# A change to a kernel

A Trainium2 kernel in raw Bass. Each change is traced through the code before it is run; then its result is given, and at the end why.

## The inputs

From the reference program:

~~~python
kernel_name = 'mk_xattn_ffn_d1_seqx_r8_7d4d0a'
~~~

The reference program's inputs, by name, type and shape:

~~~text
x: float32 [32, 128, 128]
ctx_1024: float32 [32, 128, 128]
L0_xattn_W_qkv: float32 [128, 3072]
L0_xattn_W_out: float32 [1024, 128]
L0_xattn_b_out: float32 [128]
L0_ffn_Wg: float32 [16, 128]
L0_ffn_bg: float32 [16]
L0_ffn_Wgu: float32 [16, 128, 256]
L0_ffn_bgu: float32 [16, 256]
L0_ffn_Wd: float32 [16, 128, 128]
L0_ffn_bd: float32 [16, 128]
~~~

## The kernel

This version passes the check below. Parts that the changes do not touch are left out, as marked.

~~~python
from contextlib import ExitStack
import concourse.bass as bass
from concourse import mybir
F32 = mybir.dt.float32
F16 = mybir.dt.float16
I32 = mybir.dt.int32
U32 = mybir.dt.uint32
ALU = mybir.AluOpType
ACT = mybir.ActivationFunctionType
AX = mybir.AxisListType
P = 128
HI, LO = 0, 1
# ... lines 13 to 18 left out
def xattn_moe_kernel(nc, x, ctx, W_qkv, W_out, b_out, Wg, bg, Wgu, bgu, Wd, bd, out):
    NB, S, D = x.shape
# ... lines 21 to 24 left out
    PAIRS = NB // 2
    QUADS = NH // 4
    STEPS = 2 * QUADS
# ... lines 28 to 30 left out
    ROW = P + 2
# ... lines 32 to 37 left out
    NBUF = 12
# ... lines 39 to 48 left out
    with es:
# ... lines 50 to 69 left out
        bgu_sb = sb("bgu_sb", [P, 32])
        bd_sb = sb("bd_sb", [P, 16])
        bgu_half = sb("bgu_half", [P, 2, 2, 16], F16)
        bd_half = sb("bd_half", [P, 2, 16], F16)
# ... lines 74 to 80 left out
        scale_to = sb("scale_to", [P, 8])
# ... lines 82 to 131 left out
        payload = sb("payload", [P, 2, 2, 2, ROW])
# ... lines 133 to 141 left out
        blank = z[:, :, :, :].rearrange("p a b c -> p (a b c)")[:, 0:4 * ROW].rearrange("p (k w) -> p k w", k=4)
# ... lines 143 to 149 left out
        experts_row = sb("experts_row", [1, 6 * GROUPS])
        packing = sb("packing", [1, GROUPS])
# ... lines 152 to 160 stand in the diff
        x1_ok stat2 stat2_agg rstd2_ok under2_ok shift2_ok y_ok yhalf ylow yT_mm lg_mm rank_mm
        best_ok best_at_ok choice_ok onehot_ok chosen_ok egap_ok
# ... lines 163 to 165 left out
        sum_ok fin_ok fin_sent""".split()
        s = {n: sem("s_" + n) for n in names}
        block_in = [sem(f"s_block_in{i}") for i in range(NBUF)]
# ... lines 169 to 175 left out
        def wait(eng, name, value):
            if not isinstance(value, int) or value > 0:
# ... lines 178 to 185 stand in the diff
            return not isinstance(q, int) or 0 <= q < PAIRS
        USES = {"YT": -2, "LG": -2, "V0": 1, "V1": 1, "RANK": -2, "PREP": 2, "V2": 1, "V3": 1}
        ORDER = list(USES)
        def misc_before(p, item):
            if not isinstance(p, int):
                return p * len(ORDER) + (misc_before(2, item) - 2 * len(ORDER))
            before = [(pp, it) for pp in range(p) for it in ORDER]
            before += [(p, it) for it in ORDER[:ORDER.index(item)]]
            return 6 + sum(0 <= pp + USES[it] < PAIRS for pp, it in before)
# ... lines 195 to 201 left out
        def qk_item(par, t, half):
            which, blk = (t % 4) // 2, 4 * (t // 4) + 2 * (t % 2)
            if which == 0:
                return q_nat[:, par, blk // 2, half, :, :]
            return keys[:, par, half, blk:blk + 2, :]
        def by_two(m):
            return 0 < m // STEPS < PAIRS - 1
# ... lines 209 to 214 left out
        def over_pairs(eng, body):
            for p in range(PAIRS):
                for r in range(STEPS):
                    body(p, p % 2, r)
        STAGES = 5
        def block_live(q, lag):
            return 0 <= q - lag < BPAIRS
        def over_blocks(eng, body):
# ... lines 223 to 241 stand in the diff
            return 16 * sum(tiles(v) for v in range(q % NZ, q + 1, NZ))
        def wait_sent(eng, q):
            if q >= 0:
                eng.wait_ge(z_sent[q % NZ], sent(q))
        halves = payload[:, :, :, :, 0:P].bitcast(F16)
        rows_in = stage[:, 0:NBUF * 2 * ROW].rearrange("p (b t w) -> p b t w", b=NBUF, t=2)
# ... lines 248 to 259 left out
        LAST_GROUPS = [(4 * g, 4) for g in range(NB // 4 - 1)] + [(NB - 4, 2), (NB - 2, 2)]
        gu_stage = stage[:, :].rearrange("p (e f c) -> p c e f", e=NE, c=2)
# ... lines 262 to 268 stand in the diff
        block = es.enter_context(nc.Block())
        DEEP = 4
# ... lines 271 to 275 left out
        def _(sp):
# ... lines 277 to 283 left out
            for h in range(2):
                for c in range(2):
                    for i in range(2):
                        at = 3 * INNER + (2 * h + c) * 256
                        sp.dma_start(stage[64 * i:64 * i + 64, at:at + 256].rearrange("d (j n) -> d j n", j=2),
                                     by_head[h, c, :, i].rearrange("j d n -> d j n")).then_inc(s["in_wo"], 16)
            sp.dma_start(x_sb[:, 4:NB, :], x[4:NB].rearrange("b t d -> t b d")).then_inc(in_x[1], 16)
            sp.wait_ge(s["w_lo"], 3)
            sp.dma_start(stage[:, 0:NE * D].rearrange("f (e n) -> f e n", e=NE),
                         Wd.rearrange("e f n -> f e n")).then_inc(s["in_wd"], 16)
            def clear(c):
# ... lines 295 to 297 left out
                sp.dma_start(sorted_rows[:, c * CHUNK:(c + 1) * CHUNK, :].rearrange("e (p k) w -> p e (k w)", k=DEEP),
                             blank[:, :, :].rearrange("p k w -> p (k w)").unsqueeze(1).to_broadcast([P, NE, DEEP * ROW])
# ... lines 300 to 315 left out
            for q in range(1, PAIRS):
                for g in range(2):
                    move_q(q, g)
                if q in SPREAD_AFTER:
                    first, k = SPREAD_AFTER[q]
                    sp.wait_ge(s["absmax"], first + 2)
                    sp.dma_start(magnitudes[k - 1], largest[:, first:first + 2]).then_inc(s["magnitudes_out"], 16)
                    sp.wait_ge(s["magnitudes_out"], 16 * k)
                    sp.dma_start(all_largest[:, k - 1, :], magnitudes[k - 1:k].rearrange("o p c -> o (p c)").to_broadcast([P, 2 * P])
                                 ).then_inc(s["magnitudes_in"], 16)
                if q in CLEARED_AFTER:
                    clear(CLEARED_AFTER.index(q) + 1)
                if q == 6:
                    sp.wait_ge(s["wo_lo"], 1)
                    sp.wait_ge(s["d_lo"], 8)
                    sp.dma_start(stage[:, :].rearrange("h (e n) -> h e n", e=NE),
                                 Wgu.rearrange("e h n -> h e n")).then_inc(s["in_wgu"], 16)
# ... lines 333 to 339 stand in the diff
                                 bgu_half[:, half, c, :]).then_inc(s["bias_out"], 16)
                sp.dma_start(bias_d_rows[half].rearrange("(k f) -> k f", f=16), bd_half[:, half, :]).then_inc(s["bias_out"], 16)
            sp.wait_ge(s["bias_out"], 16 * 6)
            sp.wait_ge(s["bias_zero"], 2)
            for half in range(2):
                sp.dma_start(bias_gu[half:half + 1].rearrange("o e (c f) -> o e c f", c=2),
                             bias_gu_rows[half:half + 1].rearrange("o c (e f) -> o e c f", e=NE)).then_inc(s["bias_in"], 16)
                sp.dma_start(bias_d[half:half + 1].rearrange("o e f -> o (e f)"), bias_d_rows[half:half + 1]).then_inc(s["bias_in"], 16)
# ... lines 348 to 351 left out
            sp.wait_ge(scattered[0], 64 * ((EARLY + 1) // 2))
            sp.wait_ge(scattered[1], 64 * (EARLY // 2))
# ... lines 354 to 360 stand in the diff
                            sp.wait_ge(scattered[par], 64 * (PAIRS // 2))
                    both = sp.value_load(block_starts[0:1, q:q + 1], min_val=0, max_val=2048 * 2048 - 1)
                    wait_sent(sp, q - NBUF)
                    n = P if tiles(q) == 2 else HALF
                    for t, at in enumerate((both % 2048, both // 2048)):
                        place = nc.s_assert_within(at, 0, NE * ROOM // HALF, skip_runtime_bounds_check_because="the table holds no other") * HALF
# ... lines 367 to 378 left out
        def _(act):
            for c in range(4):
                act.dma_start(ctx_sb[:, 8 * c:8 * c + 8, :], ctx[8 * c:8 * c + 8].rearrange("b t d -> t b d")).then_inc(in_ctx[c], 16)
            act.dma_start(bout_bc[:, :], b_out.rearrange("(o d) -> o d", o=1).broadcast_to([P, D])).then_inc(s["in_small"], 16)
            act.dma_start(bg_bc[:, :], bg.rearrange("(o d) -> o d", o=1).broadcast_to([P, NE])).then_inc(s["in_small"], 16)
            act.dma_start(wg_nat[:, :], Wg).then_inc(s["in_small"], 16)
            act.dma_start(bgu_sb[:, :], bgu.rearrange("e (k f) -> (e k) f", k=8)).then_inc(s["in_small"], 16)
            act.dma_start(bd_sb[:, :], bd.rearrange("e (k f) -> (e k) f", k=8)).then_inc(s["in_small"], 16)
            act.wait_ge(s["zeroed"], 6)
            nc.scalar.activation(spare[:, :], zeros[:, 0:1], ACT.Copy)
            def scale_ctx(q):
                wait(act, "prep_mm", q)
                nc.scalar.activation(xhat[:, 1, :, :], ctx_sb[:, bass.ds(q * 2, 2), :], ACT.Copy,
                                     scale=scale_to[:, 1:2]).then_inc(s["ctx_ok"], 1)
            act.wait_ge(s["scales"], 1)
            for c in range(2):
                third = slice(c * INNER, (c + 1) * INNER)
                nc.scalar.activation(w_qkv[:, HI, third], stage[:, third], ACT.Copy, scale=scale_to[:, 0:1]).then_inc(s["w_hi"], 1)
                act.wait_ge(s["w_hi"], c + 1)
                nc.scalar.activation(stage[:, third], stage[:, third], ACT.Copy, scale=scale_to[:, 0:1]).then_inc(s["w_scaled"], 1)
            act.wait_ge(s["scales"], 2)
            scale_ctx(0)
            act.wait_ge(s["v_scaled"], 1)
            nc.scalar.activation(w_qkv[:, HI, 2 * INNER:3 * INNER], stage[:, 2 * INNER:3 * INNER], ACT.Copy).then_inc(s["w_hi"], 1)
# ... lines 403 to 436 left out
            nc.scalar.activation(w_out[:, HI].rearrange("p b n -> p (b n)"), stage[:, 3 * INNER:4096], ACT.Copy,
                                 scale=scale_to[:, 2:3]).then_inc(s["wo_hi"], 1)
            act.wait_ge(s["wo_hi"], 1)
            nc.scalar.activation(stage[:, 3 * INNER:4096], stage[:, 3 * INNER:4096], ACT.Copy,
                                 scale=scale_to[:, 2:3]).then_inc(s["wo_scaled"], 1)
            def weights_high(p, r):
                k = d_chunk(p, r)
                if k is not None:
                    two = slice(2 * k, 2 * k + 2)
# ... lines 446 to 453 stand in the diff
            def step(p, par, r):
                n = p * STEPS + r
# ... lines 456 to 460 left out
                if live(p, r, 1):
                    b = (r + 1) % 2
                    wait(act, "qmax_ok", n)
                    nc.scalar.activation(nbias[:, b, :], qmax[:, b, :], ACT.Copy, scale=bias_scale).then_inc(s["nbias_ok"], 1)
                    wait(act, "nbias_ok", n)
                    wait(act, "pt_mm", n - 2)
                    for k in range(4):
                        last = nc.scalar.activation(probs[:, b, k, :], score_bank[b][:, k * P:(k + 1) * P],
                                                    ACT.Exp, bias=nbias[:, b, k:k + 1], scale=exp_scale)
                    last.then_inc(s["exp_ok"], 1)
                if r == (3 if p >= PAIRS else 5) and pair_live(p - 2):
                    wait(act, "best_ok", p * 2 - 2)
                    wait(act, "wgt2_ok", p - 2)
                    for j in range(2):
                        nc.scalar.activation(egap[:, j:j + 1], best[:, j, 0:1], ACT.Exp, bias=best[:, j, 1:2],
                                             scale=-1.0).then_inc(s["egap_ok"], 1)
# ... lines 477 to 486 left out
                if r == 7 and pair_live(p - 1):
# ... lines 488 to 491 left out
                    for j in range(2):
                        nc.scalar.activation(y[:, j, :], x_sb[:, p * 2 - 2 + j, :], ACT.Identity, bias=shift2[:, j:j + 1],
                                             scale=rstd2[:, j:j + 1]).then_inc(s["y_ok"], 1)
# ... lines 495 to 498 left out
                    wait(act, "yT_mm", p - 1)
                    nc.scalar.activation(yT[:, :], misc_bank[:, 0:256], ACT.Copy).then_inc(s["misc_free"], 1)
# ... lines 501 to 507 stand in the diff
                    n = tiles(q - 5)
# ... lines 509 to 514 stand in the diff
                    n = tiles(q)
                    nc.scalar.activation(bT[:, u % 2, 0:n].rearrange("p a b c -> p (a b c)"), t_bank(q)[:, 0:n * 256],
                                         ACT.Copy).then_inc(s["t_ok"], 1)
                if block_live(q, 3):
                    wait(act, "ht_mm", q - 2)
                    wait(act, "d_mm", q - 4)
                    n = tiles(q - 3) * P
                    nc.scalar.activation(hT[:, (u + 1) % 2, HI, 0:n], ht_bank(q - 3)[:, 0:n], ACT.Copy).then_inc(s["ht_hi"], 1)
                if block_live(q, 1):
                    wait(act, "gate_ok", q)
# ... lines 525 to 531 stand in the diff
            act.wait_ge(s["fin_sent"], 16 * len(LAST_GROUPS))
        @block.gpsimd
        def _(pool):
# ... lines 535 to 547 left out
            nc.gpsimd.memset(v[:, :, LO, :, :, DH:VW], 0.0).then_inc(s["ones_v"], 1)
# ... lines 549 to 553 left out
            def normal_rows(q):
                wait(pool, "rstd_ok", q + 1)
                wait(pool, "prep_mm", q)
                for j in range(2):
                    nc.gpsimd.tensor_scalar(xhat[:, 0, j, :], x_sb[:, q * 2 + j, :], mv[:, j, 0:1], rstd[:, j:j + 1],
                                            ALU.subtract, ALU.mult).then_inc(s["xhat_ok"], 1)
            def row_shift2(q):
                nc.gpsimd.tensor_tensor(under2[:, :], zeros[:, 0:2], mv2[:, :, 0], ALU.subtract).then_inc(s["under2_ok"], 1)
# ... lines 562 to 577 left out
            nc.gpsimd.memset(blank[:, :, P + 1:ROW].bitcast(I32), NOWHERE).then_inc(s["blank_ok"], 1)
# ... lines 579 to 586 left out
            nc.gpsimd.tensor_scalar(stage[:, 2 * INNER:3 * INNER], stage[:, 2 * INNER:3 * INNER], scale_to[:, 0:1], None,
                                    ALU.mult).then_inc(s["v_scaled"], 1)
            for c in range(3):
                third = slice(c * INNER, (c + 1) * INNER)
                pool.wait_ge(s["w_hi"], c + 1)
                if c < 2:
                    pool.wait_ge(s["w_scaled"], c + 1)
                nc.gpsimd.tensor_tensor(w_qkv[:, LO, third], stage[:, third], w_qkv[:, HI, third], ALU.subtract).then_inc(s["w_lo"], 1)
            def split_qk(q, par, t):
# ... lines 596 to 605 left out
                nc.gpsimd.tensor_tensor(qk_item(par, t, LO), each, qk_item(par, t, HI), ALU.subtract).then_inc(s["qk_split"], 1)
            inverse_root("stat_agg", 4, mv, var_eps, rstd, "rstd_ok", 2)
            normal_rows(1)
            pool.wait_ge(s["in_small"], 16 * 5)
            add_b_out(0)
            add_b_out(1)
            nc.gpsimd.memset(bias_gu[:, :, :], 0.0).then_inc(s["bias_zero"], 1)
            nc.gpsimd.memset(bias_d[:, :, :], 0.0).then_inc(s["bias_zero"], 1)
            b_up = bgu_sb[:, :].rearrange("p (f c) -> p f c", c=2)[:, :, 1]
            nc.gpsimd.tensor_scalar(b_up, b_up, 1.0, None, ALU.add).then_inc(s["bias_zero"], 1)
# ... lines 616 to 624 left out
            def scatter(q, rows, choices=(0, 1)):
# ... lines 626 to 630 left out
                for j in rows:
                    for c in choices:
# ... lines 633 to 638 stand in the diff
                return p * 2 + (adds_before(2) - 4)
            def step(p, par, r):
                adds = adds_before(p) + (r > 0 and pair_live(p + 2))
                if pair_live(p + 1) and r in VIA:
                    split_qk(p + 1, 1 - par, r)
                if r == 0 and pair_live(p + 2):
                    adds = adds + 1
                    inverse_root("stat_agg", p * 2 + 6, mv, var_eps, rstd, "rstd_ok", adds)
                if r == 1 and pair_live(p + 2):
                    normal_rows(p + 2)
                if r == 4 and pair_live(p + 2):
                    add_b_out(p + 2)
                if (p, r) == (0, 4):
                    pool.wait_ge(s["wo_hi"], 1)
# ... lines 653 to 658 stand in the diff
                    adds = adds + 1
                    inverse_root("stat2_agg", p * 2, mv2, var_eps2, rstd2, "rstd2_ok", adds)
                    row_shift2(p - 1)
                if r == 7 and pair_live(p - 1) and p < PAIRS:
                    for j in range(2):
                        wait(pool, "yhalf", p * 2 - 1 + j)
                        nc.gpsimd.tensor_tensor(halves[:, 1 - par, j, :, P:2 * P], y[:, j, :].unsqueeze(1).to_broadcast([P, 2, P]),
                                                halves[:, 1 - par, j, :, 0:P], ALU.subtract).then_inc(s["ylow"], 1)
                if r == (3 if p >= PAIRS else 6) and pair_live(p - 2):
                    denominators(p - 2)
                if r == 4 and p >= PAIRS:
                    finish_rows(p - 2)
                if (p, r) == (PAIRS + 1, 5):
                    scatter(p - 2, (0, 1))
                if (p, r) == (PAIRS, 6):
                    scatter(p - 2, (0,), (1,))
                    scatter(p - 2, (1,))
                if p <= PAIRS and pair_live(p - 3):
                    if r == 0:
                        finish_rows(p - 3)
                    if p == PAIRS and r == 1:
                        scatter(p - 3, (0, 1))
                    elif p < PAIRS and r in (1, 2, 4, 5):
                        scatter(p - 3, (r // 4,), ((r + 2) % 3,))
            over_pairs(pool, step)
            def send(q, u, i):
                if block_live(q, 5):
                    for t in range(tiles(q - 5)):
                        wait(pool, "z_ok", q * 2 - 9 + t if tiles(q - 5) == 2 else q * 2 - 8)
                        to = rows_in[:, (q - 5) % NBUF, t, P + 1:ROW].bitcast(U32)
                        nc.gpsimd.indirect_dma_start(
# ... lines 690 to 696 stand in the diff
            def link(ins):
                count[0] += 1
                ins.then_inc(s["setup"], 1)
                dve.wait_ge(s["setup"], count[0])
            def place_of(ins):
                count[0] += 1
                ins.then_inc(s["setup"], 1)
# ... lines 704 to 719 left out
            def prep_low(q, par, bank=misc_bank):
                wait(dve, "prep_hi", q + 1)
                nc.vector.tensor_tensor(xT[:, par, LO, :], bank[:, :], xT[:, par, HI, :], ALU.subtract).then_inc(s["misc_free"], 1)
            def v_low(q, par, k, bank=misc_bank):
                wait(dve, "v_hi", q * 4 + k + 1)
                heads = slice(8 * (k % 2), 8 * (k % 2) + 8)
                nc.vector.tensor_tensor(v[:, par, LO, k // 2, heads, 0:DH], bank[:, :].rearrange("p (h d) -> p h d", h=8),
                                        v[:, par, HI, k // 2, heads, 0:DH], ALU.subtract).then_inc(s["misc_free"], 1)
# ... lines 728 to 730 left out
            def first_scale(bank, k, at):
                dve.wait_ge(s["spread_mm"], k + 1)
                at_top = bank[:, at + P + 1:at + P + 2]
                link(nc.vector.tensor_scalar(at_top, bank[:, at + P:at + P + 1], TINY, 1.0 / TOP, ALU.max, ALU.mult))
                link(nc.vector.tensor_copy(scale_from[:, k:k + 1], at_top))
                nc.vector.reciprocal(scale_to[:, k:k + 1], at_top).then_inc(s["scales"], 1)
# ... lines 737 to 782 left out
            def first_low(t):
                dve.wait_ge(s["first_high"], t + 1)
                nc.vector.tensor_tensor(qk_item(0, t, LO), first_bank[t % 4][:, :].rearrange("p (i n) -> p i n", i=2),
                                        qk_item(0, t, HI), ALU.subtract).then_inc(s["first_split"], 1)
            dve.wait_ge(s["wgT_mm"], 1)
            nc.vector.tensor_copy(wg_T[:, :], out_bank[:, 0:NE]).then_inc(s["wgT_ok"], 1)
            prep_low(0, 0)
            dve.wait_ge(s["in_wo"], 16 * 8)
# ... lines 791 to 794 left out
            for t in range(4, 8):
# ... lines 796 to 799 left out
                if t == 6:
                    first_scale(out_bank, 2, 2 * P)
                    nc.vector.tensor_tensor(fac[:, 3:4], out_bank[:, 3 * P + 1:3 * P + 2], fac[:, 1:2], ALU.mult).then_inc(s["fac_out"], 1)
            def with_bias(a, k):
                dve.wait_ge(s["magnitudes_in"], 16 * k)
                link(nc.vector.tensor_reduce(top[:, a:a + 1], all_largest[:, k - 1, :], AX.X, ALU.max))
# ... lines 806 to 815 stand in the diff
            def weight_scales(p, r):
                if (p, r) == (1, 4):
# ... lines 818 to 828 stand in the diff
                    part_magnitude(stage[:, (r - 4) * 512:(r - 3) * 512])
                if (p, r) == (1, 0):
                    dve.wait_ge(s["part_max"], 11)
                    magnitude(3, part_largest[:, 7:11])
                    magnitude(4, bd_sb[:, :])
                k = d_chunk(p, r)
                if k is not None:
                    two = slice(2 * k, 2 * k + 2)
                    dve.wait_ge(s["d_hi"], k + 1)
                    nc.vector.scalar_tensor_tensor(out=w_d[:, LO, two], in0=d_stage[:, two], scalar=scale_to[:, 3:4], in1=w_d[:, HI, two],
                                                   op0=ALU.mult, op1=ALU.subtract).then_inc(s["d_lo"], 1)
                if 7 <= p < 11 and r in (1, 5):
                    dve.wait_ge(s["in_wgu"], 16)
                    at = 2 * (p - 7) + r // 4
                    part_magnitude(stage[:, at * 512:(at + 1) * 512])
                if (p, r) == (11, 0):
                    dve.wait_ge(s["part_max"], 19)
# ... lines 846 to 856 stand in the diff
                after = next_place[:, EARLY % 2, :]
                dve.wait_ge(s["setup"], count[0])
                dve.wait_ge(s["next_ok"], EARLY)
                link(nc.vector.scalar_tensor_tensor(out=blocks_i[:, :], in0=expert_no[:, :], scalar=-float(ROOM), in1=after,
                                                    op0=ALU.mult, op1=ALU.add))
                link(nc.vector.tensor_scalar(blocks_i[:, :], blocks_i[:, :], 7, None, ALU.logical_shift_right))
                link(nc.vector.tensor_copy(whole, blocks_i[:, :]))
                link(nc.vector.tensor_tensor_scan(upto[:, 0:NE], ones_row[:, 0:NE], whole, 0.0, ALU.mult, ALU.add))
                place_of(nc.vector.tensor_scalar(capped[:, 1:NE + 1], upto[:, 0:NE], float(2 * FIRST), None, ALU.min))
                link(nc.vector.tensor_scalar(passed[:, 0:NE], upto[:, 0:NE], part_no[:, :], None, ALU.is_le))
                place_of(nc.vector.tensor_tensor(used[:, :], capped[:, 1:NE + 1], capped[:, 0:NE], ALU.subtract))
                place_of(nc.vector.tensor_reduce(table_f[:, 0:1], passed[:, 0:NE], AX.X, ALU.add))
                link(nc.vector.tensor_tensor(weight[:, 0:NE], passed[:, 0:NE], whole, ALU.mult))
                place_of(nc.vector.scalar_tensor_tensor(out=base, in0=table_f[:, 0:1], scalar=float(ROOM // P), in1=part_no[:, :],
                                                        op0=ALU.mult, op1=ALU.add))
                link(nc.vector.tensor_reduce(place, weight[:, 0:NE], AX.X, ALU.add))
                nc.vector.tensor_tensor(table_f[:, 1:2], base, place, ALU.subtract).then_inc(s["table_cols"], 1)
            def make_tables(table, blocks, groups):
                n = blocks.stop - blocks.start
                starts = table[0:1, P:P + 2 * n].rearrange("o (b t) -> o b t", t=2)
                link(nc.vector.tensor_scalar(first_starts[:, blocks], starts[:, :, 0], 2.0, None, ALU.mult))
                nc.vector.scalar_tensor_tensor(out=block_starts[:, blocks], in0=starts[:, :, 1], scalar=4096.0, in1=first_starts[:, blocks],
                                               op0=ALU.mult, op1=ALU.add).then_inc(s["table_ok"], 1)
                link(nc.vector.tensor_copy(experts_row[:, 2 * blocks.start:2 * blocks.stop], table[0:1, 0:2 * n]))
                six = experts_row[:, :].rearrange("o (g k) -> o g k", k=6)[:, groups]
                link(nc.vector.tensor_copy(packing[:, groups], six[:, :, 5]))
                for k in (4, 3, 2, 1):
                    link(nc.vector.scalar_tensor_tensor(out=packing[:, groups], in0=packing[:, groups], scalar=float(NE), in1=six[:, :, k],
# ... lines 885 to 892 left out
            def other_blocks():
                dve.wait_ge(s["misc_free"], misc_before(PAIRS + 2, "V0"))
# ... lines 895 to 899 left out
                dve.wait_ge(s["setup"], counted - 1)
# ... lines 901 to 905 left out
                dve.wait_ge(s["setup"], added)
                first_left = place_of(nc.vector.tensor_scalar(left, wholes, -1.0, float(4 * WHOLE), ALU.mult, ALU.add))
                place_of(nc.vector.tensor_tensor(is_whole, last_whole, wholes, ALU.is_lt))
                dve.wait_ge(s["setup"], first_left)
# ... lines 910 to 912 left out
            def other_places():
# ... lines 914 to 918 left out
                dve.wait_ge(s["setup"], weighed)
                place_of(nc.vector.tensor_reduce(place, weight, AX.X, ALU.add))
                dve.wait_ge(s["setup"], reached)
                chosen = place_of(nc.vector.scalar_tensor_tensor(out=remaining, in0=expert_no[:, :], scalar=expert, in1=used[:, :],
                                                                 op0=ALU.is_equal, op1=ALU.mult))
                dve.wait_ge(s["setup"], based)
                link(nc.vector.scalar_tensor_tensor(out=base, in0=whole[:, 0:1], scalar=is_half, in1=base, op0=ALU.mult, op1=ALU.add))
                dve.wait_ge(s["setup"], chosen)
# ... lines 927 to 935 left out
            def table(part):
                (other_blocks, other_places, other_tables)[part]()
            dve.wait_ge(s["fac_out"], 1)
            def step(p, par, r):
                n = p * STEPS + r
                if live(p, r, 6) and ends(n - 6):
                    wait(dve, "ot_hi", taken(n - 6))
                    at = columns(n - 6)
                    nc.vector.tensor_tensor(oT[:, LO, at], ot_bank[:, at], oT[:, HI, at], ALU.subtract).then_inc(s["ot_lo"], 1)
# ... lines 945 to 964 left out
                if live(p, r, 2):
                    wait(dve, "pt_hi", n - 1)
                    nc.vector.tensor_tensor(pT[:, r % 2, LO, :], pt_bank[:, :], pT[:, r % 2, HI, :],
                                            ALU.subtract).then_inc(s["pt_lo"], 1)
# ... lines 969 to 972 left out
                if pair_live(p + 1) and r in DIRECT:
                    wait(dve, "act_high", direct_before(p + 1, r) + 1)
                    nc.vector.tensor_tensor(qk_item(1 - par, r, LO), qk_bank[:, :].rearrange("p (i n) -> p i n", i=2),
                                            qk_item(1 - par, r, HI), ALU.subtract).then_inc(s["act_split"], 1)
                if ORDER[r][0] == "V" and pair_live(p + 1):
                    v_low(p + 1, 1 - par, int(ORDER[r][1]))
                if r == 0 and pair_live(p + 2):
                    if isinstance(p, int) and p == 0:
# ... lines 981 to 997 left out
                if live(p, r, 3):
                    wait(dve, "rsum_ok", n - 2)
                    wait(dve, "ot_mm", n - 6)
                    nc.vector.tensor_tensor(o_nat[:, (r - 3) % 4, :].rearrange("p (h d) -> p h d", h=4),
                                            o_bank[:, 0:4 * (DH + 1)].rearrange("p (h w) -> p h w", h=4)[:, :, 0:DH],
# ... lines 1003 to 1012 stand in the diff
                    first_tables()
                if ORDER[r] == "RANK" and pair_live(p - 2):
# ... lines 1015 to 1032 left out
                if r == 7 and pair_live(p - 1):
                    if not isinstance(p, int) or p > 2:
# ... lines 1035 to 1038 left out
                    if p == PAIRS:
                        dve.wait_ge(s["ylow"], p * 2 - 2)
                        for j in range(2):
                            dve.wait_ge(s["yhalf"], p * 2 - 1 + j)
                            nc.vector.tensor_tensor(halves[:, 1 - par, j, :, P:2 * P], y[:, j, :].unsqueeze(1).to_broadcast([P, 2, P]),
                                                    halves[:, 1 - par, j, :, 0:P], ALU.subtract).then_inc(s["ylow"], 1)
                if r == 7 and p < PAIRS and pair_live(p - 2):
# ... lines 1046 to 1052 left out
                if isinstance(p, int):
                    weights_low(p, r)
            over_pairs(dve, step)
            def expert_steps(q, u, i):
                if block_live(q, 2):
                    wait(dve, "sig_ok", q - 1)
                    wait(dve, "h_ok", q - 2)
                    n = tiles(q - 2)
                    nc.vector.tensor_tensor(glu[:, 0:n, :], gate[:, u % 2, 0:n], sig[:, u % 2, 0:n], ALU.mult).then_inc(s["glu_ok"], 1)
                    wait(dve, "glu_ok", q - 1)
                    wait(dve, "ht_mm", q - 3)
                    nc.vector.scalar_tensor_tensor(out=hidden[:, u % 2, 0:n], in0=up[:, u % 2, 0:n], scalar=1.0 - LIMIT,
                                                   in1=glu[:, 0:n, :], op0=ALU.max, op1=ALU.mult).then_inc(s["h_ok"], 1)
                if block_live(q, 1):
                    wait(dve, "gu_mm", q)
                    wait(dve, "h_ok", q - 2)
                    b, n = (u + 1) % 2, tiles(q - 1)
                    bank = gu_bank(q - 1)[:, :].rearrange("p (t c f) -> p t c f", t=2, c=2)
                    for c, (to, most, done) in enumerate(((gate, LIMIT, "gate_ok"), (up, 1.0 + LIMIT, "up_ok"))):
                        nc.vector.tensor_scalar(to[:, b, 0:n], bank[:, 0:n, c, :], scale_from[:, 5:6], most,
                                                ALU.mult, ALU.min).then_inc(s[done], 1)
                if block_live(q, 3):
                    wait(dve, "ht_hi", q - 2)
# ... lines 1076 to 1082 stand in the diff
                nc.vector.tensor_tensor(both[:, 0], both[:, 0], both[:, 1], ALU.add).then_inc(s["sum_ok"], 1)
                dve.wait_ge(s["sum_ok"], g + 1)
# ... lines 1085 to 1088 left out
        def _(pe):
# ... lines 1090 to 1093 left out
            def prep(q, bank=misc_bank):
                wait(pe, "xhat_ok", q * 2 + 2)
                wait(pe, "ctx_ok", q + 1)
# ... lines 1097 to 1100 left out
            def project_qk(q, par, t, bank=qk_bank):
                which, blk = (t % 4) // 2, 4 * (t // 4) + 2 * (t % 2)
                src = slice(which * 256, which * 256 + 256)
                if q == 0:
                    wait(pe, "first_split", t - 3)
                elif q == 1 and t == 0:
                    wait(pe, "first_split", 8)
                elif (t - 1) % 8 in DIRECT:
# ... lines 1109 to 1111 left out
                for i in range(2):
                    col = which * INNER + (blk + i) * P
                    last = three(bank[:, i * 256:i * 256 + 256], w_qkv[:, HI, col:col + P], w_qkv[:, LO, col:col + P],
                                 xT[:, par, HI, src], xT[:, par, LO, src])
                last.then_inc(s["qk_mm"], 1)
            def project_v(par, k, bank=misc_bank):
                tok = slice(256 + (k // 2) * P, 256 + (k // 2) * P + P)
                cols = slice(2 * INNER + (k % 2) * 512, 2 * INNER + (k % 2) * 512 + 512)
                three(bank[:, :], xT[:, par, HI, tok], xT[:, par, LO, tok], w_qkv[:, HI, cols], w_qkv[:, LO, cols]
# ... lines 1121 to 1136 left out
            pe.wait_ge(s["in_small"], 16 * 5)
            nc.tensor.transpose(out_bank[:, 0:NE], wg_nat[:, :], ident[0:NE, 0:NE]).then_inc(s["wgT_mm"], 1)
# ... lines 1139 to 1142 left out
            for t in range(8):
                pe.wait_ge(s["w_lo"], min(t // 2 + 1, 3))
# ... lines 1145 to 1148 left out
                if t == 3:
                    pe.wait_ge(s["wgT_ok"], 1)
# ... lines 1151 to 1173 left out
            def step(p, par, r):
# ... lines 1175 to 1242 left out
                if live(p, r, 6) and ends(n - 6):
                    wait(pe, "ot_lo", taken(n - 6))
                    if (p, r) == (0, 6):
                        pe.wait_ge(s["wo_lo"], 1)
# ... lines 1247 to 1249 left out
                    for k in range(at.start // P, at.stop // P):
                        blk = (n - 6) // 2 % 2 * 4 + k
                        last = three(out_bank[:, 0:P], oT[:, HI, k * P:(k + 1) * P], oT[:, LO, k * P:(k + 1) * P],
                                     w_out[:, HI, blk, :], w_out[:, LO, blk, :], start=(blk == 0), stop=(blk == 7))
# ... lines 1254 to 1260 left out
            def table(part):
                if part < 2:
# ... lines 1263 to 1279 left out
            def load_experts(v):
                g = v // 3
                if g not in known:
# ... lines 1283 to 1289 stand in the diff
                    six = pe.value_load(expert_groups[0:1, g:g + 1], min_val=0, max_val=NE ** 6 - 1)
                    known[g] = [six // NE ** k % NE for k in range(6)]
# ... lines 1292 to 1295 left out
            def expert_steps(q, u, i):
                if block_live(q, 0):
                    pe.wait_ge(block_in[u], i * 32 + 32)
                    wait(pe, "t_ok", q if q <= FIRST else q - 1)
                    for t in range(tiles(q)):
                        for h in range(2):
                            at = (2 * t + h) * P
                            last = nc.tensor.transpose(t_bank(q)[:, at:at + P], rows16[:, u, t, h * P:(h + 1) * P], ident16[:, :])
                    last.then_inc(s["t_mm"], 1)
                if block_live(q, 1):
                    load_experts(q - 1)
                    wait(pe, "t_ok", q)
                    wait(pe, "up_ok", q - 2)
                    b = (u + 1) % 2
                    for t, rows, e in portions(q - 1):
                        last = plus_bias(gu_bank(q - 1)[0:rows, t * 256:(t + 1) * 256], bT[:, b, t, HI, 0:rows], bT[:, b, t, LO, 0:rows],
                                         w_gu[:, HI, e, :], w_gu[:, LO, e, :], bias_gu[:, e, :])
                    last.then_inc(s["gu_mm"], 1)
                if block_live(q, 3):
                    v = q - 3
                    wait(pe, "h_ok", v + 1)
                    wait(pe, "ht_lo", v if v <= TWO else v - 1)
                    for t in range(tiles(v)):
                        last = nc.tensor.transpose(ht_bank(v)[:, t * P:(t + 1) * P], hidden[:, v % 2, t, :], ident[:, :])
                    last.then_inc(s["ht_mm"], 1)
                if block_live(q, 4):
                    v = q - 4
                    wait(pe, "ht_lo", v + 1)
                    wait(pe, "z_ok", 2 * v if v <= TWO else 2 * v - 2)
                    for t, rows, e in portions(v):
                        at = slice(t * P, t * P + rows)
                        last = plus_bias(d_bank(v)[0:rows, t * P:(t + 1) * P], hT[:, v % 2, HI, at], hT[:, v % 2, LO, at],
# ... lines 1328 to 1334 stand in the diff
    import numpy as _np
    import concourse.bacc as _bacc
# ... lines 1337 to 1349 left out
~~~

## The check

Each version is built for the chip and then run in the instruction-level simulator with its race detector on. The run must end, and the outputs must be finite and agree with the reference within bounds. A version can fail by a data race, a semaphore race, a deadlock, NaN or inf, wrong values, a read of memory that it has not written, or a refusal by the build. The simulator fills memory that was never written with NaN and refuses most reads of bytes that still belong to an earlier tile.

## Change 1, to the kernel above

~~~diff
--- before.py
+++ after.py
@@ -152,9 +152,9 @@
         expert_groups = sb("expert_groups", [1, GROUPS], I32)
         block_starts = sb("block_starts", [1, BPAIRS], I32)
         first_starts = sb("first_starts", [1, BPAIRS])
-        names = """carrier in_small in_wo in_wd in_wgu
+        names = """in_small in_wo in_wd in_wgu
         zeroed consts pad_zero ones_v blank_ok blank_in part_max absmax largest_mm row_max_ok spread_mm scales scales2
-        w_hi w_scaled v_scaled w_lo wo_hi wo_scaled wo_lo fac_out d_hi d_lo gu_hi gu_lo magnitudes_out magnitudes_in bias_half bias_zero bias_out bias_in wgT_mm wgT_ok setup
+        w_hi w_scaled v_scaled w_lo wo_hi wo_scaled wo_lo fac_out d_hi d_lo gu_hi gu_lo gu_pool pool_part magnitudes_out magnitudes_in bias_half bias_zero bias_out bias_in wgT_mm wgT_ok setup
         factors stat stat_agg pool_add rstd_ok xhat_ok ctx_ok x_bias prep_mm prep_hi
         qk_mm qk_copied first_high first_split qk_high act_high act_split qk_split v_mm v_hi misc_free
         score_mm qmax_ok nbias_ok exp_ok pt_mm pt_hi pt_lo pv_mm rsum_ok o_ok ot_mm ot_hi ot_lo out_mm
@@ -178,8 +178,6 @@
                 eng.wait_ge(s[name], value)
         def wait_alone(eng, name, value):
             wait(eng, name, value)
-            if not isinstance(value, int):
-                eng.sem_inc(s["carrier"], 1)
         def live(p, r, lag):
             return not isinstance(p, int) or 0 <= p * STEPS + r - lag < ALLQ
         def pair_live(q):
@@ -223,19 +221,28 @@
             for q in range(BPAIRS + STAGES):
                 body(q, q % NBUF, q // NBUF)
         LAST_STEPS = [(p, r) for p in (PAIRS, PAIRS + 1) for r in range(STEPS)]
-        def over_last(step, body, table):
+        def nothing(*which):
+            pass
+        def over_last(ahead, step, body, table):
+            def blocks(q):
+                body(q, q % NBUF, q // NBUF)
             q = 0
             for p, r in LAST_STEPS:
+                beside = p * STEPS + r > PAIRS * STEPS and r < 6 + 8 * (p == PAIRS)
+                if beside:
+                    ahead(q, q % NBUF, q // NBUF)
                 step(p, p % 2, r)
-                if p * STEPS + r > PAIRS * STEPS and r < 6 + 8 * (p == PAIRS):
-                    body(q, q % NBUF, q // NBUF)
+                if beside:
+                    blocks(q)
                     q += 1
             for part in range(3):
                 table(part)
-                body(q, q % NBUF, q // NBUF)
+                ahead(q, q % NBUF, q // NBUF)
+                blocks(q)
                 q += 1
             for q in range(q, BPAIRS + STAGES):
-                body(q, q % NBUF, q // NBUF)
+                ahead(q, q % NBUF, q // NBUF)
+                blocks(q)
         def tiles(q):
             return 1 if q >= FIRST and (q - FIRST) % 3 == 2 or q == BPAIRS - 1 else 2
         def sent(q):
@@ -262,7 +269,11 @@
         d_stage = stage[:, 0:NE * D].rearrange("p (e n) -> p e n", e=NE)
         def d_chunk(p, r):
             return 2 * (p - 2) + r // 4 if 2 <= p < 6 and r in (1, 5) else None
-        GU_AT = {(15, r): (r,) for r in range(8)}
+        GU_HIGH = {(15, 0): 0, (15, 1): 4, (15, 2): 1, (15, 3): 5, (15, 4): 2, (15, 6): 3}
+        GU_LOW = {(15, 1): 0, (15, 3): 1, (15, 5): 2, (15, 7): 3}
+        GU_POOL = {(15, 0): 6, (15, 2): 4, (15, 3): 5, (15, 5): 7}
+        def high_of(k):
+            return list(GU_HIGH.values()).index(k) + 1
         def gu_part(k):
             half, e4 = k % 2, slice(4 * (k // 2), 4 * (k // 2) + 4)
             return gu_stage[:, half, e4], w_gu[:, HI, e4, half * P:(half + 1) * P], w_gu[:, LO, e4, half * P:(half + 1) * P]
@@ -333,7 +344,7 @@
             wait(sp, "cleared", 16 * CHUNKS)
             sp.dma_start(sorted_rows[:, TOK:ROOM, :].rearrange("e p w -> p e w"),
                          blank[:, 0, :].unsqueeze(1).to_broadcast([P, NE, ROW])).then_inc(s["cleared"], 16)
-            sp.wait_ge(s["bias_half"], 3)
+            sp.wait_ge(s["bias_half"], 2)
             for half in range(2):
                 for c in range(2):
                     sp.dma_start(bias_gu_rows[half, c].rearrange("(k f) -> k f", f=16),
@@ -354,7 +365,12 @@
             def load(q, u, i):
                 if block_live(q, 0):
                     if q < NBUF:
-                        sp.wait_ge(s["gu_lo"], 2 * (((q + 1) * 2 * ROW - 1) // 1024 + 1))
+                        fourth = ((q + 1) * 2 * ROW - 1) // 1024
+                        sp.wait_ge(s["gu_lo"], min(2 * fourth + 2, 4))
+                        if fourth == 2:
+                            sp.wait_ge(s["gu_pool"], 3)
+                        elif fourth == 3:
+                            sp.wait_ge(s["gu_pool"], 4)
                     if q == FIRST:
                         sp.wait_ge(s["table_ok"], 3)
                         for par in range(2):
@@ -446,8 +462,8 @@
                     act.wait_ge(s["scales2"], 1)
                     act.wait_ge(s["in_wd"], 16)
                     nc.scalar.activation(w_d[:, HI, two], d_stage[:, two], ACT.Copy, scale=scale_to[:, 3:4]).then_inc(s["d_hi"], 1)
-                for k in GU_AT.get((p, r), ()):
-                    source, high, low = gu_part(k)
+                if (p, r) in GU_HIGH:
+                    source, high, low = gu_part(GU_HIGH[p, r])
                     act.wait_ge(s["scales2"], 2)
                     act.wait_ge(s["ctx_ok"], PAIRS)
                     nc.scalar.activation(high, source, ACT.Copy, scale=scale_to[:, 5:6]).then_inc(s["gu_hi"], 1)
@@ -501,7 +517,7 @@
                 if isinstance(p, int):
                     weights_high(p, r)
             over_pairs(act, step)
-            def expert_steps(q, u, i):
+            def outputs(q, u, i):
                 if block_live(q, 5):
                     wait(act, "d_mm", q - 4)
                     wait_sent(act, q - 5 - NZ)
@@ -509,6 +525,7 @@
                     for t in range(n):
                         nc.scalar.activation(z[:, (q - 5) % NZ, t, :], d_bank(q - 5)[:, t * P:(t + 1) * P], ACT.Copy,
                                              scale=rows_in[:, (q - 5) % NBUF, t, P:P + 1]).then_inc(s["z_ok"], 2 // n)
+            def expert_steps(q, u, i):
                 if block_live(q, 0):
                     wait(act, "t_mm", q + 1)
                     wait(act, "gu_mm", q - 1)
@@ -525,7 +542,7 @@
                     wait(act, "glu_ok", q - 2)
                     n = tiles(q - 1)
                     nc.scalar.activation(sig[:, (u + 1) % 2, 0:n], gate[:, (u + 1) % 2, 0:n], ACT.Sigmoid, scale=ALPHA).then_inc(s["sig_ok"], 1)
-            over_last(step, expert_steps, lambda part: None)
+            over_last(outputs, step, expert_steps, nothing)
             for g, (first, n) in enumerate(LAST_GROUPS):
                 act.wait_ge(s["fin_ok"], g + 1)
                 act.dma_start(out[first:first + n].rearrange("b t d -> t b d"), x_sb[:, first:first + n, :]).then_inc(s["fin_sent"], 16)
@@ -633,6 +650,34 @@
                         nc.gpsimd.indirect_dma_start(
                             out=places, out_offset=bass.IndirectOffsetOnAxis(ap=slots[:, q % 2, 2 * j + c:2 * j + c + 1], axis=0),
                             in_=payload[:, q % 2, j, c, :], in_offset=None).then_inc(scattered[q % 2], 16)
+            pool_parts = [0]
+            def part(ins):
+                pool_parts[0] += 1
+                ins.then_inc(s["pool_part"], 1)
+            def gate_up(k):
+                source, high, low = gu_part(k)
+                pool.wait_ge(s["scales2"], 2)
+                if k in GU_HIGH.values():
+                    pool.wait_ge(s["gu_hi"], high_of(k))
+                else:
+                    pool.wait_ge(s["ctx_ok"], PAIRS)
+                part(nc.gpsimd.tensor_scalar(source, source, scale_to[:, 5:6], None, ALU.mult))
+                pool.wait_ge(s["pool_part"], pool_parts[0])
+                if k not in GU_HIGH.values():
+                    part(nc.gpsimd.tensor_copy(high, source))
+                    pool.wait_ge(s["pool_part"], pool_parts[0])
+                nc.gpsimd.tensor_tensor(low, source, high, ALU.subtract).then_inc(s["gu_pool"], 1)
+            def split_biases():
+                pool.wait_ge(s["scales2"], 2)
+                part(nc.gpsimd.tensor_scalar(bd_sb[:, :], bd_sb[:, :], scale_to[:, 3:4], None, ALU.mult))
+                part(nc.gpsimd.tensor_scalar(bgu_sb[:, :], bgu_sb[:, :], scale_to[:, 5:6], None, ALU.mult))
+                pool.wait_ge(s["pool_part"], pool_parts[0])
+                by_part = bgu_sb[:, :].rearrange("p (f c) -> p c f", c=2)
+                part(nc.gpsimd.tensor_copy(bd_half[:, HI, :], bd_sb[:, :]))
+                part(nc.gpsimd.tensor_copy(bgu_half[:, HI], by_part))
+                pool.wait_ge(s["pool_part"], pool_parts[0])
+                nc.gpsimd.tensor_tensor(bd_half[:, LO, :], bd_sb[:, :], bd_half[:, HI, :], ALU.subtract).then_inc(s["bias_half"], 1)
+                nc.gpsimd.tensor_tensor(bgu_half[:, LO], by_part, bgu_half[:, HI], ALU.subtract).then_inc(s["bias_half"], 1)
             def adds_before(p):
                 if isinstance(p, int):
                     return 2 + sum((pp + 2 < PAIRS) + (0 <= pp - 1 < PAIRS) for pp in range(p))
@@ -653,6 +698,10 @@
                     pool.wait_ge(s["wo_scaled"], 1)
                     nc.gpsimd.tensor_tensor(w_out[:, LO].rearrange("p b n -> p (b n)"), stage[:, 3 * INNER:4096],
                                             w_out[:, HI].rearrange("p b n -> p (b n)"), ALU.subtract).then_inc(s["wo_lo"], 1)
+                if (p, r) in GU_POOL:
+                    gate_up(GU_POOL[p, r])
+                if (p, r) == (PAIRS - 2, 4):
+                    split_biases()
                 if (p, r) == (PAIRS, 5):
                     scatter(p - 2, (0,), (0,))
                 if r == 6 and pair_live(p - 1):
@@ -690,7 +739,7 @@
                             out=results, out_offset=bass.IndirectOffsetOnAxis(ap=to, axis=0),
                             in_=z[:, (q - 5) % NZ, t, :], in_offset=None,
                             bounds_check=2 * TOK - 1, oob_is_err=False).then_inc(z_sent[(q - 5) % NZ], 16)
-            over_last(step, send, lambda part: None)
+            over_last(nothing, step, send, nothing)
         @block.vector
         def _(dve):
             count = [0]
@@ -806,10 +855,6 @@
                 link(nc.vector.tensor_scalar(scale_from[:, a:a + 1], top[:, a:a + 1], TINY, 1.0 / TOP, ALU.max, ALU.mult))
                 nc.vector.reciprocal(scale_to[:, a:a + 1], scale_from[:, a:a + 1]).then_inc(s["scales2"], 1)
                 dve.wait_ge(s["scales2"], k)
-            def split(hi, lo, src, scale):
-                link(nc.vector.tensor_scalar(hi, src, scale, None, ALU.mult))
-                nc.vector.scalar_tensor_tensor(out=lo, in0=src, scalar=scale, in1=hi,
-                                               op0=ALU.mult, op1=ALU.subtract).then_inc(s["bias_half"], 1)
             def first_weights(q):
                 wait(dve, "denom_ok", q + 1)
                 nc.vector.reciprocal(payload[:, q % 2, :, 0, P], denom[:, :]).then_inc(s["wgt_ok"], 1)
@@ -818,11 +863,6 @@
                     with_bias(3, 1)
                 if (p, r) == (12, 2):
                     with_bias(5, 2)
-            def split_biases():
-                split(bd_half[:, HI, :], bd_half[:, LO, :], bd_sb[:, :], scale_to[:, 3:4])
-                for c in range(2):
-                    split(bgu_half[:, HI, c, :], bgu_half[:, LO, c, :],
-                          bgu_sb[:, :].rearrange("p (f c) -> p c f", c=2)[:, c], scale_to[:, 5:6])
             def weights_low(p, r):
                 if p == 0 and r >= 4:
                     dve.wait_ge(s["in_wd"], 16)
@@ -846,11 +886,11 @@
                     magnitude(5, part_largest[:, 11:19])
                     dve.wait_ge(s["bias_zero"], 3)
                     magnitude(6, bgu_sb[:, :])
-                for k in GU_AT.get((p, r), ()):
-                    gate_up_low(k)
+                if (p, r) in GU_LOW:
+                    gate_up_low(GU_LOW[p, r])
             def gate_up_low(k):
                 source, high, low = gu_part(k)
-                dve.wait_ge(s["gu_hi"], k + 1)
+                dve.wait_ge(s["gu_hi"], high_of(k))
                 nc.vector.scalar_tensor_tensor(out=low, in0=source, scalar=scale_to[:, 5:6], in1=high,
                                                op0=ALU.mult, op1=ALU.subtract).then_inc(s["gu_lo"], 1)
             def first_blocks():
@@ -1003,10 +1043,8 @@
                                             rsum[:, :].unsqueeze(2).to_broadcast([P, 4, DH]), ALU.mult).then_inc(s["o_ok"], 1)
                 if r == 4 and p >= PAIRS:
                     first_weights(p - 2)
-                if (p, r) == (PAIRS - 1, 0):
+                if (p, r) == (0, 5):
                     block_order()
-                if (p, r) == (PAIRS - 1, 2):
-                    split_biases()
                 if (p, r) == (PAIRS - 1, 3):
                     first_blocks()
                 if (p, r) == (PAIRS - 1, 6):
@@ -1076,7 +1114,7 @@
                     n = tiles(q - 3) * P
                     nc.vector.tensor_tensor(hT[:, (u + 1) % 2, LO, 0:n], ht_bank(q - 3)[:, 0:n], hT[:, (u + 1) % 2, HI, 0:n],
                                             ALU.subtract).then_inc(s["ht_lo"], 1)
-            over_last(step, expert_steps, table)
+            over_last(nothing, step, expert_steps, table)
             for g, (first, n) in enumerate(LAST_GROUPS):
                 dve.wait_ge(results_in[g % 4], 32 * (g // 4 + 1))
                 both = r_in[:, g % 4, :, 0:n]
@@ -1283,7 +1321,8 @@
                     known.pop(g - 3, None)
                     if g == 0:
                         pe.wait_ge(s["table_ok"], 2)
-                        pe.wait_ge(s["gu_lo"], 8)
+                        pe.wait_ge(s["gu_lo"], 4)
+                        pe.wait_ge(s["gu_pool"], 4)
                         pe.wait_ge(s["bias_in"], 16 * 4)
                     if g == FIRST // 3:
                         pe.wait_ge(s["table_ok"], 4)
@@ -1328,7 +1367,7 @@
                                          w_d[:, HI, e, :], w_d[:, LO, e, :], bias_d[:, e, :])
                     last.then_inc(s["d_mm"], 1)
             over_pairs(pe, step)
-            over_last(step, expert_steps, table)
+            over_last(expert_steps, step, nothing, table)
 _INS = ["x", "ctx_1024", "L0_xattn_W_qkv", "L0_xattn_W_out", "L0_xattn_b_out", "L0_ffn_Wg", "L0_ffn_bg",
         "L0_ffn_Wgu", "L0_ffn_bgu", "L0_ffn_Wd", "L0_ffn_bd"]
 def kernel(**inputs):
~~~

### Trace

1. The hunks, in order.
- Names: `carrier` goes, `gu_pool` and `pool_part` come.
- `wait_alone`: the `sem_inc` goes.
- `over_last`: gains `ahead`, run before `step`; `nothing` is added.
- `GU_AT` becomes `GU_HIGH`, `GU_LOW`, `GU_POOL`, `high_of` (stage, `w_gu`).
- SP: `bias_half` wait 3 becomes 2; the block loads wait on `gu_lo` and `gu_pool`.
- ACT: high parts follow `GU_HIGH`; `outputs` is split off and runs ahead.
- Pool: `gate_up` and `split_biases` are added, called in pair 15 and at (14,4).
- DVE: loses `split` and `split_biases`; low parts follow `GU_LOW`; `block_order` moves from (PAIRS-1,0) to (0,5).
- PE: waits `gu_lo` 4 and `gu_pool` 4; its block steps run ahead of `step`.

2. Sizes. The ctx load takes 4 chunks of 8, so NB = 32 and PAIRS = 16. STEPS is 8, as `r == 7` and `USES` show. Stage is 4096 wide and holds NE*256, so NE = 16. `gu_part(k)` covers stage columns 1024*(k//2) to +1023, one parity of the innermost index.

3. `carrier`. Was the increment live? It ran only for a non-int value, and `over_pairs` passes Python ints. No printed line uses `carrier` otherwise. The semaphore total rises by one, and the printed names are below the 256 on the core, of which some are reserved.

4. Part coverage. ACT makes highs in the order 0,4,1,5,2,3, so `high_of` gives 0→1, 4→2, 1→3, 5→4, 2→5, 3→6. DVE makes lows 0,1,2,3. Pool handles 6,4,5,7, making high and low for 6 and 7, and low for 4 and 5. All eight highs and lows are written exactly once.

5. Waits for highs. DVE at (15,1), (15,3), (15,5), (15,7) waits for `gu_hi` 1, 3, 5, 6. ACT reaches these at (15,0), (15,2), (15,4), (15,6). Pool at (15,2) needs 2, from ACT (15,1); at (15,3) it needs 4, from ACT (15,3). Can ACT (15,3) need Pool work queued behind that wait? Printed Pool work after it in this pair is scatter at r 4 and 5, `gate_up(7)` at r 5, the roots, `row_shift2` and denominators at r 6, and ylow at r 7, all later. No cycle appears.

6. In-place write of `source` by Pool. Parts 4 and 5 are read by ACT first; Pool waits for `gu_hi` 2 or 4 before `tensor_scalar(source, source, ...)`. Parts 6 and 7 have no ACT reader. Is part 4's write beside ACT's read of part 5 a race? They take alternate 4-byte words (c = 0 against c = 1), so no byte is shared. The earlier DVE `part_magnitude` reads end before `part_max` 19, then `magnitude`, the DMA round trip and `scales2` 2, which Pool awaits. The Wgu load is ordered by the same chain through `in_wgu`.

7. Pool's own chain. Scale, wait on `pool_part`, copy, wait, subtract. The Trainium skill says consecutive Pool instructions are no barrier between Q7 cores; here each dependent read has a semaphore wait as well. Operands are all SBUF, so the ban on PSUM for GpSimd is met. Source, high and low are all [128,4,128].

8. Overwritten memory under `w_gu`. `w_gu` fp16 is 2*16*256*2 = 16 KiB, the same as `ctx_sb`, and ACT waits `ctx_ok` for PAIRS before writing. Pool waits that itself for 6 and 7, and through `gu_hi` for 4 and 5. The wait is for all 16 pairs, so writing experts 12–15 earlier in pair 15 is covered for that tensor.

9. SP loads. Block q ends in fourth ((q+1)*260-1)//1024. q = 0: fourth 0, `gu_lo` 2, parts 0 and 1 done. q = 3: 1039, fourth 1, `gu_lo` 4. q = 7: 2079, fourth 2, plus `gu_pool` 3, which is parts 6, 4, 5. q = 11: 3119, fourth 3, plus `gu_pool` 4. Every overwritten fourth has been fully read. PE's waits of 4 and 4 cover all of `w_gu`.

10. Biases. Pool at (14,4) waits `scales2` 2, set at DVE (12,2). That follows `magnitude(6, bgu_sb[:, :])`, which follows `bias_zero` 3, so the `b_up` addition and the DVE reads are finished. `magnitude(4, bd_sb)` feeds `scales2` 1. Both scales are followed by one wait on the whole count, both copies likewise. `by_part` is [128,2,16], as is `bgu_half[:, HI]`. Two `bias_half` increments match SP's wait for 2, and the high halves were finished before either low started. SP waits there after its pair loop; Pool (14,4) needs only earlier moves.

11. Order in `over_last`. Block step q sits beside n = 129+q, q = 0..12. PE now runs its block step q before PE step 129+q. Its needs: `t_ok` q from ACT block step q-1; `h_ok` q-2 and `ht_lo` q-3 from DVE block step q-1. Both lie behind the other engines' step 128+q, whose PE part is already issued. The tight one is `z_ok` 2v with v = q-4, that is 2(q-4). ACT reaches that only in `outputs(q)`, which handles block q-5. Left after ACT step 129+q, it could wait for PE's later step.

12. The moved `outputs` answers that. `outputs(q)` now precedes ACT step 129+q and needs `d_mm` q-4, from PE block step q-1. For q = 5: PE wants `z_ok` 2, ACT wants `d_mm` 1, made at PE q = 4. Its `wait_sent` concerns block q-5-NZ, sent in an earlier Pool turn. ACT block step q then waits `t_mm` q+1, made by PE q beforehand. For a late trip, q = 12, the same offsets hold; in the three table turns PE still runs `table(part)` before its block step. No cycle.

13. PE start-up. Block step 0 needs `block_in[0]`, then at q = 1 `table_ok` 2, `gu_pool` 4 and `bias_in` 64. Printed producers are in pairs 14 and 15: DVE first tables at (15,6), Pool part 7 at (15,5), DVE low 3 at (15,7). None needs PE step 129 by a printed line.

14. PSUM banks. PE's block writes now precede one attention step more. The definitions of `t_bank`, `gu_bank`, `ht_bank`, `d_bank` and most of PE's step are left out. By lags, exp of the last score is at ACT 128 and PE's transpose of it would be at 129. `gu_bank` is first written at q = 1, before 130; `ht_bank` at q = 3, before 132; `d_bank` at q = 4, before 133. DVE reads pt at 129 and o at 130, so there is room for the usual waits. Only the q = 0 write of `t_bank` moves ahead of step 129, and its bank is not printed. No printed line shows a conflict.

15. `block_order` at (0,5). Its body is left out, so whether it reads constants already ordered or writes bytes still used cannot be settled. `link` counts are taken at build time, so moving it renumbers `setup` consistently on DVE. The removed DVE split takes its links with it, and later waits use `count[0]` or returned places.

16. Weighing. Counts, part order, in-place scaling and the block pipeline close on printed waits. The arithmetic is unchanged apart from the engine used. The riskiest new access is Pool's in-place write of stage, closed by `pool.wait_ge(s["gu_hi"], high_of(k))`. Remaining doubt lies in the unprinted `block_order` and in the bank used by PE's first early transpose. The forecast is a pass.

Verdict before the run: it passes the check (chance of passing: 77 in 100).

### Result

The version passed the check. It also gave the right result on a Trainium2 chip.

## Why change 1 passed

A near version deadlocked:

~~~text
DeadlockException: Deadlock detected!
simulate(): machine quiescent with 10 timeline(s) still parked — deadlock:
  Core 0: ACT waits for PE, PE waits for ACT.
  Core 0: ACT is stuck at I-4060 (Activation, kernel.py:511): s_yT_mm (Sem184) is 15 and must be >= 16. PE I-17085 (Matmult, kernel.py:1248) would add 1, but comes 16 instructions after I-20532, where PE is stuck.
  Core 0: PE is stuck at I-20532 (FusedRegOps, just before kernel.py:1309): s_z_ok (Sem216) is 4 and must be >= 6. ACT I-4062 (Activation, kernel.py:521) would add 1, but comes 1 instruction after I-4060, where ACT is stuck; 67 more instructions would add to it.
[cut]
~~~

From that version to this one (the hunks that bear on the fault; 2 others are left out):

~~~diff
--- before.py
+++ after.py
@@ -222,21 +222,26 @@
                 body(q, q % NBUF, q // NBUF)
         LAST_STEPS = [(p, r) for p in (PAIRS, PAIRS + 1) for r in range(STEPS)]
-        def over_last(step, body, table, body_first=False):
+        def nothing(*which):
+            pass
+        def over_last(ahead, step, body, table):
+            def blocks(q):
+                body(q, q % NBUF, q // NBUF)
             q = 0
             for p, r in LAST_STEPS:
                 beside = p * STEPS + r > PAIRS * STEPS and r < 6 + 8 * (p == PAIRS)
-                if not body_first:
-                    step(p, p % 2, r)
                 if beside:
-                    body(q, q % NBUF, q // NBUF)
+                    ahead(q, q % NBUF, q // NBUF)
+                step(p, p % 2, r)
+                if beside:
+                    blocks(q)
                     q += 1
-                if body_first:
-                    step(p, p % 2, r)
             for part in range(3):
                 table(part)
-                body(q, q % NBUF, q // NBUF)
+                ahead(q, q % NBUF, q // NBUF)
+                blocks(q)
                 q += 1
             for q in range(q, BPAIRS + STAGES):
-                body(q, q % NBUF, q // NBUF)
+                ahead(q, q % NBUF, q // NBUF)
+                blocks(q)
         def tiles(q):
             return 1 if q >= FIRST and (q - FIRST) % 3 == 2 or q == BPAIRS - 1 else 2
@@ -513,5 +518,5 @@
                     weights_high(p, r)
             over_pairs(act, step)
-            def expert_steps(q, u, i):
+            def outputs(q, u, i):
                 if block_live(q, 5):
                     wait(act, "d_mm", q - 4)
@@ -521,4 +526,5 @@
                         nc.scalar.activation(z[:, (q - 5) % NZ, t, :], d_bank(q - 5)[:, t * P:(t + 1) * P], ACT.Copy,
                                              scale=rows_in[:, (q - 5) % NBUF, t, P:P + 1]).then_inc(s["z_ok"], 2 // n)
+            def expert_steps(q, u, i):
                 if block_live(q, 0):
                     wait(act, "t_mm", q + 1)
@@ -537,5 +543,5 @@
                     n = tiles(q - 1)
                     nc.scalar.activation(sig[:, (u + 1) % 2, 0:n], gate[:, (u + 1) % 2, 0:n], ACT.Sigmoid, scale=ALPHA).then_inc(s["sig_ok"], 1)
-            over_last(step, expert_steps, lambda part: None)
+            over_last(outputs, step, expert_steps, nothing)
             for g, (first, n) in enumerate(LAST_GROUPS):
                 act.wait_ge(s["fin_ok"], g + 1)
@@ -1362,5 +1368,5 @@
                     last.then_inc(s["d_mm"], 1)
             over_pairs(pe, step)
-            over_last(step, expert_steps, table, body_first=True)
+            over_last(expert_steps, step, nothing, table)
 _INS = ["x", "ctx_1024", "L0_xattn_W_qkv", "L0_xattn_W_out", "L0_xattn_b_out", "L0_ffn_Wg", "L0_ffn_bg",
         "L0_ffn_Wgu", "L0_ffn_bgu", "L0_ffn_Wd", "L0_ffn_bd"]
~~~

The place most easily broken is the circle between PE and ACT once PE's block step runs ahead of its attention step.

At (17, 0), n = 136 and the block step is q = 7. PE's `wait(pe, "z_ok", 2 * v if v <= TWO else 2 * v - 2)` has v = 3 and needs 6. The last two of those come from ACT's output of block 2, which is `q - 5`.

In the near version PE used `body_first=True` while ACT kept those outputs in `expert_steps`, after `step`. The message shows the circle. PE holds at `s_z_ok` 4 of 6. ACT holds at `s_yT_mm` 15 of 16, and the matmul that would raise it comes 16 instructions after PE's stop. ACT's next `z_ok` increment comes one instruction after its own stop.

Here `over_last(outputs, step, expert_steps, nothing)` puts `outputs(7)` before ACT's step. It needs `wait(act, "d_mm", q - 4)`, which is 3, and PE's block step 6 gives that. So `z_ok` reaches 6 without PE's step 136. PE's other waits on ACT and DVE in this block step are met by their block steps up to q - 1, and `block_in` comes from SP's loads. The deciding rule is from the code: each engine's waits hold up everything behind them in its program, so no wait may need an increment queued behind the wait it feeds.

The trace in hindsight. The forecast was right. Steps 11 and 12 decided it: they singled out `z_ok` 2(q-4), named ACT's block q-5 as its source and closed it with the moved `outputs`. They worked q = 5, while the near run stopped at q = 7, with the same offsets. 

Step 8's shared memory of `w_gu` and `ctx_sb`, step 14's banks and step 15's `block_order` rested on left-out lines. The pass shows that the checker found no fault in the early `t_bank` write or in `block_order` at (0, 5). Step 3's room for semaphores was not counted in full. The message numbers one 216, and the build accepted this version.

To carry over. When one engine's pipelined work is moved ahead of its other work, list each wait in the moved part and find where its producer stands in the other engine's program. The producer must come before any wait there that needs the work just overtaken.
